# A change to a kernel

A Trainium2 kernel in raw Bass. Each change is traced through the code before it is run; then its result is given, and at the end why.

## The kernel

This version passes the check below. Parts that the changes do not touch are left out, as marked.

~~~python
import numpy as np
import concourse.bass as bass
from concourse import mybir
from contextlib import ExitStack
F32 = mybir.dt.float32
BF16 = mybir.dt.bfloat16
I32 = mybir.dt.int32
ALU = mybir.AluOpType
ACT = mybir.ActivationFunctionType
AX = mybir.AxisListType.X
ds = bass.ds
P = 128
N, E, H = 6250, 100000, 128
TYPES, RELS, BASES = 4, 64, 8
# ... lines 15 to 17 left out
NW = -(-N // P) + 1
NP = NW * P
LASTW, LASTN = N // P, N % P
EC = -(-E // P)
LAST_EC = E - (P - 1) * EC
SPARE = EC - LAST_EC
# ... lines 24 to 31 left out
DT = -(-EC // G) * G
DG = DT // G
SLOTS_D = P * DT
assert EC + NW - 1 <= TILES
BUCKETS = TYPES * NW
REAL = TYPES * (NW - 1)
CHUNK = REAL // 2
VG = -(-(EC + REAL - 1) // G)
VT = VG * G
COLS = 4
KG = -(-EC // COLS)
BATCH = 4
PF, SF = 6, 2
F_SRC, F_SRCT, F_KEYB, F_KEY, F_REL, F_WEIGHT = range(6)
SW = H + 2
HW = H + 4
LAG0 = 3
BATCH_TILES = 16
STEPS = TILES // BATCH_TILES
assert STEPS * BATCH_TILES == TILES and 2 * RELS == P
EARLY, EARLIER = 36, 12
MANY = 4 * P
CHUNKS = [(w, min(w + 8, NW)) for w in range(0, NW, 8)]
# ... lines 55 to 60 stand in the diff
FIELD_ROWS = DT // FIELD_CHUNKS
FIELDS = (F_KEY, F_SRCT, F_REL, F_WEIGHT)
HALF = TILES // 2
assert FIELD_ROWS * FIELD_CHUNKS == DT and FIELD_ROWS <= P
REG_DVE, REG_PE, REG_SP = 32, 64, 96
PLACES, NEEDED, FREED = DG + VG, DG + VG + TILES, DG + VG + TILES + GROUPS
def bcast_mid(ap, n):
    return ap.unsqueeze(1).to_broadcast([ap.shape[0], n, ap.shape[1]])
def bcast_last(ap, n):
    return ap.unsqueeze(2).to_broadcast([ap.shape[0], ap.shape[1], n])
class Scope:
    def __init__(self, nc, name):
        self.nc, self.name, self.ctx, self.work, self.sems = nc, name, ExitStack(), ExitStack(), []
# ... lines 74 to 94 left out
def chained(engine, semaphore):
    count = [0]
    def link(instruction):
        count[0] += 1
        instruction.then_inc(semaphore, 1)
        engine.wait_ge(semaphore, count[0])
    return link
def wait(engine, semaphore, value):
    if not isinstance(value, int) or value > 0:
        engine.wait_ge(semaphore, value)
# ... lines 105 to 110 left out
def for_groups(engine, stages, ring=R, groups=GROUPS):
    lags = [lag for lag, _ in stages]
    iters = groups // ring
# ... lines 114 to 120 left out
    with engine.Fori(1, iters - 1) as i:
        for r in range(ring):
            step(ring * i + r, i, r)
    for k in range(ring * (iters - 1), groups + max(lags)):
        step(k, k // ring, k % ring)
def each_group(stages, groups, ring):
    lags = [lag for lag, _ in stages]
    for k in range(min(lags), groups + max(lags)):
        for lag, stage in stages:
            if 0 <= k - lag < groups:
                stage(k - lag, (k - lag) % ring)
def gather_groups(pool, ring, freed, gathered, parts, groups=GROUPS):
    for g in range(groups):
        slot = g % ring
        wait(pool, freed, g - ring + 1)
# ... lines 136 to 146 left out
def bring_windows(pool, q, parts):
    def bring(w, z, first):
        wait(pool, q["turned"], w - 1)
# ... lines 150 to 156 left out
def norm_vector(v, link, q, X, Y, tmp, st, n, relu=True):
    link(v.tensor_reduce(st[:, 0, :], X[:, :, :], AX, ALU.add))
    link(v.tensor_scalar(st[:, 0, :], st[:, 0, :], 1.0 / H, None, ALU.mult))
    v.tensor_tensor(Y[:, :, :], X[:, :, :], bcast_last(st[:, 0, :], H), ALU.subtract).then_inc(q["centred"], 1)
# ... lines 161 to 164 left out
    link(v.reciprocal(st[:, 1, :], st[:, 2, :]))
    link(v.tensor_tensor(Y[:, :, :], Y[:, :, :], bcast_last(st[:, 1, :], H), ALU.mult))
    if relu:
        link(v.tensor_scalar(Y[:, :, :], Y[:, :, :], 0.0, None, ALU.max))
def norm_scalar(act, q, Y, tmp, st, n):
    act.wait_ge(q["centred"], 2 * n + 1)
    act.activation(tmp[:, :, :], Y[:, :, :], ACT.Square).then_inc(q["squared"], 1)
    act.wait_ge(q["centred"], 2 * n + 2)
    act.activation(st[:, 2, :], st[:, 1, :], ACT.Sqrt).then_inc(q["squared"], 1)
def load_nodes(sp, X, x, loaded):
# ... lines 175 to 185 stand in the diff
        self.own = place(2 * COLS * n).rearrange("p (z c) -> p z c", z=2) if together else None
        self.hot, self.used, self.counted, self.totalled, self.firsts, self.based, self.pieced, self.ranked, self.owned, self.picked = (
            s.sem(f"{name}_{x}") for x in ("hot", "used", "counted", "totalled", "firsts", "based", "pieced", "ranked", "owned", "picked"))
    def columns(self, k):
        return range(COLS * k, min(COLS * (k + 1), EC))
# ... lines 191 to 197 stand in the diff
            c0, n = columns[0], len(columns)
            numbers = self.numbers if i < KG else self.K["iota"][:, 0:self.n]
            v.tensor_tensor(self.hot_of(i, 0, n).rearrange("p (c b) -> p c b", b=self.n), bcast_last(self.bucket[:, c0:c0 + n], self.n),
                            bcast_mid(numbers, n), ALU.is_equal).then_inc(self.hot, 1)
        else:
            for j, c in enumerate(columns):
                o = v.tensor_scalar(self.hot_of(i, j), self.K["iota_b"][:, 0:self.n], self.bucket[:, c:c + 1], None, ALU.is_equal)
            o.then_inc(self.hot, 1)
    def count(self, pe, k):
        pe.wait_ge(self.hot, k + 1)
        h, q, n = k // QH, k % QH, len(self.columns(k))
        row = self.K["slide"][:, QH - 1 - q:2 * QH - 1 - q]
        for j in range(n):
            m = pe.matmul(self.count_bank[0:QH, h * self.n:(h + 1) * self.n], row, self.hot_of(k, j),
# ... lines 212 to 218 stand in the diff
        for h in range(2):
            m = pe.matmul(self.total, self.K["ones"][0:QH, :], self.counts[:, h, :], start=(h == 0), stop=(h == 1))
        m.then_inc(self.totalled, 1)
    def base(self, pe, b, first):
        wait(pe, self.pieced, b - 1)
        at = self.base_banks[b % 2][0:QR, 0:self.n]
        for h in range(2):
            pe.matmul(at, self.K["rows_before"][0:QH, 2 * b + h, :], self.counts[:, h, :], start=(h == 0), stop=False)
        pe.matmul(at, self.K["ones"][0:1, 0:QR], first[0:1, :], start=False, stop=True).then_inc(self.based, 1)
    def cut(self, v, link, b):
        v.wait_ge(self.based, b + 1)
        wait(v, self.pieced, b)
        link(v.tensor_copy(self.whole, self.base_banks[b % 2][0:QR, 0:self.n]))
        link(v.tensor_tensor(self.whole, self.whole, self.K["masks"][0:QR, 0:1].to_broadcast([QR, self.n]), ALU.bitwise_and))
        v.tensor_copy(self.pieces[:, b, :], self.whole).then_inc(self.pieced, 1)
    def slots(self, pe, k):
        pe.wait_ge(self.hot, KG + k + 1)
        pe.wait_ge(self.pieced, k // QB + 1)
        wait(pe, self.owned if self.together else self.picked, k - 1)
        n = len(self.columns(k))
        chosen = self.K["choose"][:, k % QB:k % QB + 1].to_broadcast([QR, P])
        for first in range(0, n, self.per):
            count = min(self.per, n - first)
            bank = self.psum[k % 2][first // self.per][:, 0:count * self.n]
            def columns_from(j):
                return bank[:, (j - first) * self.n:].rearrange("p (c b) -> p c b", b=self.n)
            pe.matmul(columns_from(first), chosen, bcast_mid(self.pieces[:, k // QB, :], count), start=True, stop=False)
            for j in range(first + count - 1):
                at = max(j + 1, first)
                pe.matmul(columns_from(at), self.K["ones_b"][:, :], bcast_mid(self.hot_of(KG + k, j), first + count - at),
                          start=False, stop=False)
            m = pe.matmul(bank, self.K["before_b"][:, :], self.hot_of(KG + k, first, count), start=False, stop=True)
        m.then_inc(self.ranked, 1)
        pe.nop().then_inc(self.used, 1)
    def pick(self, v, k, rows):
        v.wait_ge(self.ranked, k + 1)
        columns = self.columns(k)
        if self.together:
            c0, n = columns[0], len(columns)
            own = self.own[:, k % 2, 0:n * self.n]
            wait(v, self.picked, k - 1)
            v.tensor_tensor(own, self.hot_of(KG + k, 0, n), self.psum[k % 2][0][:, 0:n * self.n], ALU.mult).then_inc(self.owned, 1)
            v.wait_ge(self.owned, k + 1)
            v.tensor_reduce(self.slot[:, c0:c0 + n], own.rearrange("p (c b) -> p c b", b=self.n), AX, ALU.add).then_inc(self.picked, 1)
        else:
            for j, c in enumerate(columns):
                at = self.psum[k % 2][j // self.per][:, (j % self.per) * self.n:(j % self.per + 1) * self.n]
                o = v.tensor_tensor_reduce(self.hot_of(KG + k, j), self.hot_of(KG + k, j), at,
                                           1.0, 0.0, ALU.mult, ALU.add, self.slot[:, c:c + 1])
            o.then_inc(self.picked, 1)
        if k % BATCH == BATCH - 1 or k == KG - 1:
            v.wait_ge(self.picked, k + 1)
            rows(COLS * (k // BATCH) * BATCH, min(COLS * (k + 1), EC))
def prologue(nc, A, D, K, region):
    with Scope(nc, "pro") as s:
        flat_region = region[:, :, :].rearrange("p b c -> p (b c)")
        taken = [0]
        def view(n):
            taken[0] += n
            assert taken[0] <= (BUCKETS + 1) * SW
            return flat_region[:, taken[0] - n:taken[0]]
        src, dst, typ, rel = (view(EC).bitcast(I32) for _ in range(4))
        weight, bucket_d, slot_d = view(EC), view(EC), view(EC)
        at_zero = taken[0]
        zero = view(DT * PF)
        zero_s = view(TILES * SF)
        view(max(0, NW * H - DT * PF - TILES * SF))
        tmp_flat = flat_region[:, at_zero:at_zero + NW * H]
        tmp = tmp_flat.rearrange("p (w h) -> p w h", w=NW)
        wini, keyi, keyi_s = (view(EC).bitcast(I32) for _ in range(3))
        hot_d = view(4 * COLS * BUCKETS // 2).bitcast(BF16).rearrange("p (z c) -> p z c", z=4)
        counted = view(2 * VT + 3 * DG)
        total, first, u1, tb, c3 = (view(BUCKETS) for _ in range(5))
        ntd, endd, offd = view(NW), view(NW), view(NW)
# ... lines 293 to 295 left out
        tcol, tlast, passed_w = view(VT), view(DG), view(TP)[0:NW, :]
        inti, group = view(VT).bitcast(I32), view(VG).bitcast(I32)
# ... lines 298 to 305 left out
        wa, wb = (after_norm(TYPES * SW).rearrange("p (t c) -> p t c", c=SW) for _ in range(2))
        bias = after_norm(TYPES * SW).rearrange("p (t c) -> p t c", c=SW)
        after_norm(2 * TP - 3 * TYPES * SW)
        hot_s = after_norm(4 * COLS * NW // 2).bitcast(BF16).rearrange("p (z c) -> p z c", z=4)
        tcol_s, passed_s = (flat_x[0:NW, n * TP:(n + 1) * TP] for n in range(2))
        assert 2 * TP <= late[0]
        bucket_s, slot_s = after_norm(EC), after_norm(EC)
        oa = after_norm(2 * TYPES * SW).rearrange("p (z c) -> p z c", z=2)
        hT = after_norm(2 * P).rearrange("p (z c) -> p z c", z=2)
        payd = K["slots"][:, 0:EC, :]
        pays = K["pays"]
        row_d, row_s = s.sb("row_d", [P, EC], I32), K["row_s"]
        spare_d, spare = s.sb("spare_d", [P, SPARE]), s.sb("spare", [P, SPARE])
        rowi, tilei = s.sb("rowi", [P, COLS * BATCH], I32), s.sb("tilei", [P, COLS * BATCH], I32)
        rowf, tilef = s.sb("rowf", [P, COLS * BATCH]), s.sb("tilef", [P, COLS * BATCH])
        cols = s.sb("cols", [P, 8])
        nti, nt, end, off = s.sb("nti", [P, NW], I32), s.sb("nt", [P, NW]), s.sb("end", [P, NW]), s.sb("off", [P, NW])
        masks = s.sb("masks_f", [P, 4])
        K["masks"] = s.sb("masks", [P, 1], I32)
        K.update({n: s.sb(n, [P, P], BF16) for n in ("ones_b", "before_b")})
        K["slide"], K["choose"] = s.sb("slide", [P, 2 * QH - 1], BF16), s.sb("choose", [QR, QB], BF16)
        K["rows_before"] = view(2 * BLOCKS * QR)[0:QH, :].rearrange("p (b r) -> p b r", r=QR)
        group_of = s.sb("group_of", [P, QR])
        piece = s.sb("piece", [P, 3])
        bank = s.ps("bank", [P, 8, 512])
# ... lines 331 to 342 stand in the diff
        half = TYPES * SW // 2
        ptr, pa, pb = bank[:, 6:8, :], bank[:, 0:2, :], bank[:, 2:4, :]
        taba = D["tab_src"].rearrange("(w p t) c -> w p (t c)", p=P, t=TYPES)
        block = s.block()
        def counted_with(w):
            return range(min(16 * w, KG), min(16 * (w + 1), KG))
# ... lines 349 to 354 stand in the diff
            for p0, p1 in ((0, 112), (112, P - 1)):
                engine.dma_start(t[p0:p1, :], a[p0 * EC:p1 * EC].rearrange("(p c) -> p c", c=EC)).then_inc(semaphore, 16)
            engine.dma_start(t[P - 1:P, 0:LAST_EC], a[(P - 1) * EC:E].rearrange("(p c) -> p c", p=1)).then_inc(semaphore, 16)
        @block.sync
        def _(sp):
            sp.wait_ge(q["cleared"], 1)
            edge_array(sp, dst, A["dst"], q["loaded_d"])
            edge_array(sp, src, A["src"], q["loaded_r"])
            edge_array(sp, rel, A["edge_type_64"], q["loaded_r"])
            sp.wait_ge(q["patterned"], 1)
# ... lines 365 to 370 left out
            for t in range(TYPES):
                sp.dma_start(wa[:, t, 0:H], A["L0_gnn_W1"][t, 0:H, :]).then_inc(q["w_loaded"], 16)
                sp.dma_start(wb[:, t, 0:H], A["L0_gnn_W1"][t, H:2 * H, :]).then_inc(q["w_loaded"], 16)
                sp.dma_start(wa[:, t, H:H + 1], A["L0_gnn_attn_w"][t, 0:H].rearrange("(p a) -> p a", a=1)).then_inc(q["w_loaded"], 16)
                sp.dma_start(wb[:, t, H:H + 1], A["L0_gnn_attn_w"][t, H:2 * H].rearrange("(p a) -> p a", a=1)).then_inc(q["w_loaded"], 16)
            for t in range(TYPES):
                sp.dma_start(bias[:, t, 0:H], A["L0_gnn_b1"][t:t + 1, :].to_broadcast([P, H])).then_inc(q["w_loaded"], 16)
                sp.dma_start(bias[:, t, H:H + 1], A["L0_gnn_attn_b"][t:t + 1].rearrange("(a b) -> a b", a=1).to_broadcast([P, 1])).then_inc(q["w_loaded"], 16)
            sp.wait_ge(q["tabled"], 1)
            sp.dma_start(D["tile_of"], regs[REG_DVE:REG_DVE + 1, VT:VT + TILES].bitcast(F32)).then_inc(q["tiles_out"], 16)
            for w in range(NW):
                sp.wait_ge(q["pa_out"], w + 1)
# ... lines 383 to 385 left out
            sp.wait_ge(q["tiles_out"], 16)
            for z in range(2):
                sp.wait_ge(K["scattered"][z], 16 * (EC // 2))
            sp.dma_start(K["slots"][:, :, :], D["slots_d"][0:SLOTS_D, :].rearrange("(p t) f -> p t f", t=DT)).then_inc(q["slots_in"], 16)
            sp.wait_ge(q["slots_in"], 16)
        @block.gpsimd
        def _(pool):
            link = chained(pool, q["pool"])
            pool.iota(K["iota"][:, :], [[1, K["iota"].shape[1]]], base=0, channel_multiplier=0,
                      allow_small_or_imprecise_dtypes=True).then_inc(q["iota"], 1)
            pool.iota(K["pid"][:, :], [[0, 1]], base=0, channel_multiplier=1,
                      allow_small_or_imprecise_dtypes=True).then_inc(q["iota"], 1)
# ... lines 398 to 402 left out
            pool.iota(spare[:, :], [[P, SPARE]], base=SLOTS + P - 1, channel_multiplier=0,
                      allow_small_or_imprecise_dtypes=True).then_inc(q["iota"], 1)
            pool.iota(c3, [[TYPES, NW], [1, TYPES]], base=1, channel_multiplier=0,
                      allow_small_or_imprecise_dtypes=True).then_inc(q["iota"], 1)
            pool.iota(tcol, [[1, VT]], base=0, channel_multiplier=0, allow_small_or_imprecise_dtypes=True).then_inc(q["iota"], 1)
            pool.iota(tlast, [[G, DG]], base=G - 1, channel_multiplier=0,
                      allow_small_or_imprecise_dtypes=True).then_inc(q["iota"], 1)
            pool.iota(group_of[:, :].rearrange("p (a b) -> p a b", a=3), [[0, 3], [1, QB]], base=0, channel_multiplier=0,
                      allow_small_or_imprecise_dtypes=True).then_inc(q["iota"], 1)
            pool.wait_ge(q["iota"], 7)
# ... lines 413 to 416 left out
            o.then_inc(q["triangles"], 1)
            pool.wait_ge(q["zeroed"], 32)
            pool.wait_ge(q["paid"], 3)
            for c in range(EC):
                if c % (COLS * BATCH) == 0:
                    pool.wait_ge(q["rows_d"], c // (COLS * BATCH) + 1)
# ... lines 423 to 428 left out
        def _(act):
# ... lines 430 to 444 left out
            def turned(w):
                z = w % 2
                act.wait_ge(q["turned"], w + 1)
                wait(act, q["pb_done"], w - 1)
                act.activation(hT[:, z, :], ptr[:, z, 0:P], ACT.Copy).then_inc(q["copied"], 1)
            def source_rows(w):
                z = w % 2
                act.wait_ge(q["pa_done"], w + 1)
                wait(act, stored_a[z], (w - z) * 8)
                act.activation(oa[:, z, :].rearrange("p (a c) -> p a c", a=2), pa[:, :, 0:half], ACT.Copy).then_inc(q["pa_out"], 1)
            turned(0)
            for w in range(NW):
                if w + 1 < NW:
                    turned(w + 1)
                source_rows(w)
        @block.vector
        def _(v):
            link = chained(v, q["dve"])
            for t, value in ((src, NP), (dst, NP), (typ, 0), (rel, 0)):
                v.memset(t[:, LAST_EC:EC], value)
            link(v.memset(weight[:, LAST_EC:EC], 0.0))
# ... lines 466 to 469 left out
            v.wait_ge(q["iota"], 2)
            link(v.tensor_scalar(K["ident"][:, :], K["iota"][:, 0:P], K["pid"][:, 0:1], None, ALU.is_equal))
            v.tensor_scalar(piece[:, 0:1], K["pid"][:, 0:1], 0.0, None, ALU.is_ge)
            v.tensor_scalar(piece[:, 1:2], K["pid"][:, 0:1], float(QB), None, ALU.is_ge)
            link(v.tensor_scalar(piece[:, 2:3], K["pid"][:, 0:1], float(2 * QB), None, ALU.is_ge))
# ... lines 475 to 478 left out
            v.tensor_copy(K["masks"][:, :], masks[:, 3:4])
            v.tensor_copy(K["ident_b"][:, :], K["ident"][:, :])
            v.tensor_scalar(K["before_b"][:, :], K["iota"][:, 0:P], K["pid"][:, 0:1], None, ALU.is_gt)
            v.memset(K["slide"][:, :], 0.0)
            link(v.tensor_copy(K["iota_b"][:, :], K["iota"][:, 0:BUCKETS]))
            link(v.memset(K["slide"][:, QH - 1:QH], 1.0))
            link(v.tensor_tensor(K["choose"][:, :], K["ident"][0:QR, 0:QB], K["ident"][0:QR, QB:2 * QB], ALU.add))
            link(v.tensor_tensor(K["choose"][:, :], K["choose"][:, :], K["ident"][0:QR, 2 * QB:QR], ALU.add))
            v.wait_ge(q["loaded_d"], 16 * 6)
            v.tensor_scalar(wini, dst, 7, None, ALU.logical_shift_right)
# ... lines 489 to 496 stand in the diff
            link(v.tensor_copy(total, D_.total))
            by_type = total.rearrange("p (w t) -> p w t", t=TYPES)
            link(v.tensor_reduce(ntd, by_type, AX, ALU.add))
            link(v.tensor_tensor_scan(endd, ntd, K["ones"][:, 0:NW], 0.0, ALU.add, ALU.mult))
            link(v.tensor_tensor(offd, endd, ntd, ALU.subtract))
            starts = first.rearrange("p (w t) -> p w t", t=TYPES)
            link(v.tensor_copy(starts[:, :, 0], offd))
            for t in range(1, TYPES):
                link(v.tensor_tensor(starts[:, :, t], starts[:, :, t - 1], by_type[:, :, t - 1], ALU.add))
            v.nop().then_inc(D_.firsts, 1)
            D_.hots(v, KG)
            D_.cut(v, link, 0)
            v.wait_ge(q["loaded_r"], 16 * 9)
            v.scalar_tensor_tensor(payd[:, :, F_SRCT].bitcast(I32), src, float(TYPES), typ, ALU.mult, ALU.add).then_inc(q["paid"], 1)
            v.scalar_tensor_tensor(payd[:, :, F_KEYB], bucket_d, float(P), keyi, ALU.mult, ALU.add).then_inc(q["paid"], 1)
            link(v.tensor_scalar(spare_d[:, :], wini[:, LAST_EC:EC], float(NW), None, ALU.is_equal))
            link(v.tensor_tensor(spare_d[:, :], spare_d[:, :], spare[:, :], ALU.mult))
            def rows_of(slot, row, done, tiles):
                def rows(c0, c1):
                    n = c1 - c0
                    at = slot[:, c0:c1]
                    if c1 > LAST_EC:
                        d0 = max(c0, LAST_EC)
                        link(v.tensor_tensor(slot[:, d0:c1], slot[:, d0:c1], spare_d[:, d0 - LAST_EC:c1 - LAST_EC], ALU.add))
# ... lines 521 to 525 left out
                    v.scalar_tensor_tensor(row[:, c0:c1], rowf[:, 0:n], float(tiles), tilef[:, 0:n], ALU.mult, ALU.add).then_inc(done, 1)
                return rows
            rows = rows_of(slot_d, row_d, q["rows_d"], DT)
            D_.hots(v, KG + 1)
            for k in range(KG):
                if k % QB == QB // 2 and k // QB + 1 < BLOCKS:
                    D_.cut(v, link, k // QB + 1)
                if k + 2 < KG:
                    D_.hots(v, KG + k + 2)
                D_.pick(v, k, rows)
            link(v.tensor_tensor(u1, first, total, ALU.add))
            link(v.tensor_copy(inti[:, 0:BUCKETS], u1))
            link(v.tensor_scalar(inti[:, 0:BUCKETS], inti[:, 0:BUCKETS], 7, None, ALU.logical_shift_right))
            link(v.tensor_copy(tb, inti[:, 0:BUCKETS]))
            link(v.tensor_copy(ntd, tb.rearrange("p (w t) -> p w t", t=TYPES)[:, :, TYPES - 1]))
            v.tensor_tensor(endd, ntd, K["iota"][:, 1:NW + 1], ALU.add)
# ... lines 542 to 548 stand in the diff
                v.tensor_scalar(passed_u[:, c, :], tcol[0:CHUNK, :], cols[0:CHUNK, c:c + 1], None, ALU.is_ge)
                v.tensor_scalar(passed_t[:, c, :], tlast[0:CHUNK, :], cols[0:CHUNK, 2 + c:3 + c], None, ALU.is_ge)
            v.tensor_scalar(passed_o, tlast[0:NW - 1, :], cols[0:NW - 1, 5:6], None, ALU.is_ge)
            v.tensor_scalar(passed_w[:, :], tcol[0:NW, 0:TP], cols[0:NW, 4:5], None, ALU.is_ge).then_inc(q["passed"], 1)
            v.wait_ge(q["table"], 1)
            for h in range(2):
                v.tensor_scalar(K["tile_win"][0:1, 0, h * (TP // 2):(h + 1) * (TP // 2)], bank[0:1, 6 + h, 0:TP // 2], float(NW - 1), None, ALU.min)
            v.wait_ge(q["zeroed"], 32)
            link(v.tensor_copy(bt.rearrange("p (h c) -> p h c", h=2), bank[:, 0:2, 0:VT // 2]))
            link(v.tensor_tensor(tau, tcol, bt, ALU.subtract))
            link(v.tensor_scalar(tau, tau, float(DT - 1), None, ALU.min))
# ... lines 560 to 566 left out
            link(v.tensor_scalar(group[REG_SP:REG_SP + 1, :], fours(inti, REG_SP)[:, :, G - 1], 2, None, ALU.logical_shift_right))
            v.tensor_scalar(regs[REG_SP:REG_SP + 1, DG:DG + VG], group[REG_SP:REG_SP + 1, :], 1.0, None, ALU.add)
            v.tensor_scalar(K["negoff"][:, :], bt, -float(P), None, ALU.mult)
            v.memset(K["keep"][:, 0:1], 0.0)
            v.tensor_tensor(K["keep"][:, 1:VT], bt[:, 1:VT], bt[:, 0:VT - 1], ALU.is_equal)
            of_pair, last_of = wv[:, 0:TP], bt[:, 0:DG]
            link(v.tensor_tensor(of_pair.rearrange("p (h c) -> p h c", h=2), tcol[:, 0:TP].rearrange("p (h c) -> p h c", h=2),
                                 bank[:, 6:8, 0:TP // 2], ALU.subtract))
            link(v.tensor_tensor(last_of, tlast, bank[:, 3, 0:DG], ALU.add))
            link(v.tensor_scalar(last_of, last_of, float(TILES - 1), float(G), ALU.min, ALU.add))
            link(v.tensor_tensor(tlast, tlast, bank[:, 2, 0:DG], ALU.add))
            link(v.tensor_scalar(inti[:, 0:DG], tlast, float(G), None, ALU.add))
# ... lines 579 to 584 left out
            link(v.tensor_scalar(group[REG_SP:REG_SP + 1, 0:GROUPS],
                                 inti[REG_SP:REG_SP + 1, 0:TILES].rearrange("a (g j) -> a g j", j=G)[:, :, G - 1], 2, None, ALU.logical_shift_right))
            link(v.tensor_scalar(regs[REG_SP:REG_SP + 1, NEEDED:NEEDED + GROUPS], group[REG_SP:REG_SP + 1, 0:GROUPS], 1.0, None, ALU.add))
            v.nop().then_inc(q["tabled"], 1)
            v.tensor_scalar(wini, src, 7, None, ALU.logical_shift_right)
# ... lines 590 to 595 left out
            v.memset(bias[:, :, H + 1:SW], 0.0).then_inc(q["w_cleared"], 1)
            link(v.tensor_copy(bucket_s, wini))
            link(v.tensor_copy(S_.numbers, K["iota"][:, 0:NW]))
            v.wait_ge(q["paid_s"], 1)
            v.nop().then_inc(q["normed"], 1)
            def target_rows(w):
                if w == 0:
                    v.wait_ge(q["w_loaded"], 16 * 6 * TYPES)
                    v.wait_ge(q["w_cleared"], 1)
                v.wait_ge(q["pb_done"], w + 1)
                v.tensor_tensor(flat(region[:, TYPES * w + 1:TYPES * w + 1 + TYPES, :]).rearrange("p (a c) -> p a c", a=2),
                                bias[:, :, :].rearrange("p (a t) c -> p a (t c)", a=2), pb[:, :, 0:half], ALU.add).then_inc(q["pb_out"], 1)
            rows = rows_of(slot_s, row_s, q["rows_s"], TILES)
            for w in range(NW):
                if w == COUNTING:
                    S_.take_counts(v)
                    v.wait_ge(S_.totalled, 1)
                    link(v.tensor_copy(off[:, :], S_.total))
                    link(v.tensor_scalar(nti[:, :], off[:, :], float(P - 1), None, ALU.add))
# ... lines 615 to 618 left out
                    link(v.tensor_scalar(off[:, :], off[:, :], float(P), None, ALU.mult))
# ... lines 620 to 622 left out
                    S_.hots(v, KG)
                    S_.hots(v, KG + 1)
                for k in counted_with(w):
                    S_.hots(v, k)
                target_rows(w)
                for k in ranked_with(w):
                    if k + 2 < KG:
                        S_.hots(v, KG + k + 2)
                    S_.pick(v, k, rows)
            v.nop().then_inc(q["ends"], 1)
            v.wait_ge(q["cols"], 2)
            link(v.tensor_copy(cols[0:NW, 4:5], bank[0:NW, 7, 0:1]))
            n = K["iota"].shape[1]
            for first_t in range(0, TP, n):
                width = min(n, TP - first_t)
                o = v.tensor_scalar(tcol_s[:, first_t:first_t + width], K["iota"][0:NW, 0:width], float(first_t), None, ALU.add)
            link(o)
            v.tensor_scalar(passed_s, tcol_s, cols[0:NW, 4:5], None, ALU.is_ge).then_inc(q["passed"], 1)
            v.wait_ge(q["table"], 2)
            for h in range(2):
# ... lines 643 to 650 stand in the diff
            D_.base(pe, 0, first)
            for k in range(KG):
                if k % QB == QB // 4 and k // QB + 1 < BLOCKS:
                    D_.base(pe, k // QB + 1, first)
                D_.slots(pe, k)
            pe.wait_ge(q["ends"], 1)
            for n, row in enumerate((u1, tb)):
                for c in range(2):
                    pe.matmul(bank[0:CHUNK, 4, 2 * n + c:2 * n + c + 1], row[0:1, c * CHUNK:(c + 1) * CHUNK], K["ones"][0:1, 0:1], start=True, stop=True)
            pe.matmul(bank[0:NW, 4, 5:6], ntd[0:1, :], K["ones"][0:1, 0:1], start=True, stop=True)
            pe.matmul(bank[0:NW, 4, 4:5], endd[0:1, :], K["ones"][0:1, 0:1], start=True, stop=True).then_inc(q["cols"], 1)
            pe.wait_ge(q["passed"], 1)
            pe.matmul(bank[:, 3, 0:DG], K["ones"][0:NW - 1, :], passed_o, start=True, stop=True)
            for h in range(2):
                pe.matmul(bank[:, 6 + h, 0:TP // 2], K["ones"][0:NW - 1, :], passed_w[0:NW - 1, h * (TP // 2):(h + 1) * (TP // 2)], start=True, stop=True)
                for c in range(2):
                    pe.matmul(bank[:, h, 0:VT // 2], K["ones"][0:CHUNK, :], passed_u[:, c, h * (VT // 2):(h + 1) * (VT // 2)], start=(c == 0), stop=(c == 1))
            for c in range(2):
                m = pe.matmul(bank[:, 2, 0:DG], K["ones"][0:CHUNK, :], passed_t[:, c, :], start=(c == 0), stop=(c == 1))
# ... lines 670 to 672 left out
            pe.wait_ge(q["w_cleared"], 1)
            pe.wait_ge(q["w_loaded"], 16 * 6 * TYPES)
            def turn(w):
                wait(pe, q["copied"], w - 1)
                pe.transpose(ptr[:, w % 2, 0:P], hid[:, w, :], K["ident"][:, :]).then_inc(q["turned"], 1)
            def products(w):
                z = w % 2
                pe.wait_ge(q["copied"], w + 1)
                wait(pe, q["pa_out"], w)
                for c in range(2):
                    m = pe.matmul(pa[:, c, 0:half], hT[:, z, :], wa[:, 2 * c:2 * c + 2, :].rearrange("p a c -> p (a c)"), start=True, stop=True)
                m.then_inc(q["pa_done"], 1)
                wait(pe, q["pb_out"], w)
                for c in range(2):
                    m = pe.matmul(pb[:, c, 0:half], hT[:, z, :], wb[:, 2 * c:2 * c + 2, :].rearrange("p a c -> p (a c)"), start=True, stop=True)
                m.then_inc(q["pb_done"], 1)
            turn(0)
            for w in range(NW):
# ... lines 691 to 699 left out
                for k in counted_with(w):
                    S_.count(pe, k)
                for k in ranked_with(w):
                    S_.slots(pe, k)
            pe.wait_ge(q["pa_out"], NW)
            pe.wait_ge(q["pb_out"], NW)
            pe.wait_ge(q["ends"], 2)
            pe.matmul(bank[0:NW, 7, 0:1], end[0:1, :], K["ones"][0:1, 0:1], start=True, stop=True).then_inc(q["cols"], 1)
# ... lines 708 to 711 left out
def load_windows_of(nc, K, side, g, before=0):
    if isinstance(g, int):
        first = max(G * g - before, 0)
        at = slice(first, G * (g + 1))
    else:
        at = ds(g * G - before, G + before)
# ... lines 718 to 721 left out
def edges0(nc, A, D, K, region):
    with Scope(nc, "edge0") as s:
        place = K["x"][:, :, :].rearrange("p w h -> p (w h)")
        used = [0]
        def view(n):
# ... lines 727 to 732 left out
        hot = s.sb("hot", [P, 4, G, P])
# ... lines 734 to 736 left out
        q = {n: s.sem(n) for n in ("counted", "hot", "turned", "copied", "summed", "scored", "hidden", "product", "added",
# ... lines 738 to 768 left out
        def _(v):
            v.memset(hidden[:, :, :, H + 1:H + 2], 1.0).then_inc(q["counted"], 1)
            tile_and_bucket = {}
            def hots(g, slot):
                words = tile_and_bucket[g] = load_registers(mybir.EngineType.DVE, REG_DVE, G * g, G, DT * 256 - 1)
                wait(v, q["product"], g - 3)
                for j in range(G):
                    tile = (words[j] >> 8).with_bounds(min_val=0, max_val=DT - 1)
                    o = v.tensor_scalar(hot[:, slot, j, :], K["iota"][:, 0:P], slots[:, ds(tile, 1), F_KEYB],
                                        K["negoff"][:, G * g + j:G * g + j + 1], ALU.subtract, ALU.is_equal)
                o.then_inc(q["hot"], 1)
# ... lines 780 to 789 left out
        def _(pe):
# ... lines 791 to 793 left out
            def turn_hots(g, slot):
                pe.wait_ge(q["hot"], g + 1)
                wait(pe, q["copied"], g - 1)
                for j in range(G):
                    m = pe.transpose(p_t[:, slot % 2, j * P:(j + 1) * P], hot[:, slot, j, :], K["ident"][:, :])
                m.then_inc(q["turned"], 1)
            def inputs(g, slot):
                values = places_and_buckets.pop(g)
                pe.wait_ge(q["copied"], g + 1)
                wait(pe, q["hidden"], g - 1)
                for j in range(G):
                    place, bucket = values[j].with_bounds(min_val=0, max_val=R0 * G - 1), values[G + j]
# ... lines 806 to 818 left out
        def _(act):
            def copy_hots(g, slot):
                groups = act.value_load(regs[REG_SP:REG_SP + 1, DG + g:DG + g + 1], min_val=1, max_val=DG)
                act.wait_ge(q["turned"], g + 1)
                wait(act, q["summed"], g - 1)
                act.wait_ge(q["tiles_in"], groups)
                act.activation(hotT[:, slot % 2, :], p_t[:, slot % 2, :], ACT.Copy).then_inc(q["copied"], 1)
# ... lines 826 to 838 left out
def middle(nc, A, D, K, region):
# ... lines 840 to 842 left out
    with Scope(nc, "mid") as s:
# ... lines 844 to 848 left out
        place = X[:, :, :].rearrange("p w h -> p (w h)")
        used = [0]
        def view(n, z=1, parts=P):
# ... lines 852 to 903 left out
        def _(sp):
# ... lines 905 to 936 left out
            for z in range(2):
                sp.wait_ge(K["scattered"][2 + z], 16 * (EC // 2))
# ... lines 939 to 942 left out
        def _(pe):
# ... lines 944 to 974 left out
            def turn(b, u):
# ... lines 976 to 983 left out
                m.then_inc(q["turned"], 1)
# ... lines 985 to 1025 left out
        def _(act):
# ... lines 1027 to 1044 left out
            def even(b, u):
                n = width(b)
                act.wait_ge(q["turned"], 6 * b + u + 1)
# ... lines 1048 to 1091 left out
        def _(v):
# ... lines 1093 to 1101 left out
            for h in range(2):
                for c in range(FIELD_CHUNKS):
                    at = h * FIELD_CHUNKS + c
                    wait(v, q["taken"], at - 1)
                    v.tensor_scalar(chosen[at % 2][0:FIELD_ROWS, 0:HALF], tile_of[:, h * HALF:(h + 1) * HALF], float(FIELD_ROWS * c), K["pid"][0:FIELD_ROWS, 0:1],
                                    ALU.subtract, ALU.is_equal).then_inc(q["chosen"], 1)
# ... lines 1108 to 1110 left out
                    o = v.tensor_scalar(ramps[h][:, first:first + n], K["iota"][:, 0:n], float(h * HALF + first), -float(P), ALU.add, ALU.mult)
# ... lines 1112 to 1128 left out
            def relation_hots(n):
                v.wait_ge(relrow_in[n % 4], 32 * (n // 4 + 1))
                wait(v, q["coef_sum"], n - 2)
                v.tensor_scalar(relhot[n % 3], relrow[n % 4], rel_number[:, 0:1], None, ALU.is_equal).then_inc(q["relhot_done"], 1)
# ... lines 1133 to 1151 left out
            def odd(b, u):
                n = width(b)
                v.wait_ge(q["turned"], 6 * b + u + 1)
# ... lines 1155 to 1157 left out
                else:
                    v.tensor_copy(cT[:, 0:n], p_t[0:TYPES, 1, 0:n]).then_inc(q["odd_out"], 1)
# ... lines 1160 to 1215 left out
def edges1(nc, D, K, acc):
    with Scope(nc, "edge1") as s:
# ... lines 1218 to 1250 left out
        def _(act):
# ... lines 1252 to 1275 left out
            def weights(g, slot, turn):
                act.wait_ge(q["turned"], g + 1)
# ... lines 1278 to 1281 left out
        def _(v):
# ... lines 1283 to 1294 left out
            def others(g, slot, turn):
                wait(v, q["score_done"], g - 1)
                v.tensor_tensor(other[:, slot % 2, :, :], bcast_mid(K["iota"][:, 0:P], G),
                                bcast_last(slots[:, ds(g * G, G), 1], P), ALU.not_equal).then_inc(q["other_done"], 1)
# ... lines 1299 to 1303 left out
            def deviations(g, slot, turn):
                z = slot % 2
                v.wait_ge(q["tmax_done"], g + 1)
                wait(v, q["turned"], g - 1)
# ... lines 1308 to 1337 left out
        def _(pe):
# ... lines 1339 to 1349 left out
            def turn_weights(g, slot, turn):
# ... lines 1351 to 1354 left out
                m.then_inc(q["turned"], 1)
# ... lines 1356 to 1363 left out
def norm_by_chunks(v, link, q, X, Y, tmp, st):
    def centre(c):
# ... lines 1366 to 1368 left out
        v.tensor_tensor(Y[:, w0:w1, :], X[:, w0:w1, :], bcast_last(st[:, 0, w0:w1], H), ALU.subtract).then_inc(q["centred"], 1)
# ... lines 1370 to 1374 left out
    def divide(c):
# ... lines 1376 to 1378 left out
        v.scalar_tensor_tensor(Y[:, w0:w1, :], Y[:, w0:w1, :], 0.0, bcast_last(st[:, 1, w0:w1], H), ALU.max, ALU.mult).then_inc(q["normed"], 1)
# ... lines 1380 to 1390 left out
def finish1_tables2(nc, A, D, K, attended, acc):
    X, hid = K["x"], K["h"]
    C = BASES * H
    with Scope(nc, "tab2") as s:
# ... lines 1395 to 1423 left out
        def _(pe):
            pe.wait_ge(q["loaded"], 48)
            def turn(w):
                pe.wait_ge(q["normed"], w // 8 + 1)
                wait(pe, q["copied"], w - 1)
                pe.transpose(p_t[:, w % 2, 0:P], hid[:, w, :], K["ident"][:, :]).then_inc(q["turned"], 1)
            def products(w):
                z = w % 2
                pe.wait_ge(q["copied"], w + 1)
# ... lines 1433 to 1443 left out
        def _(act):
            square, root = roots_by_chunks(act, q, hid, tmp, st)
            def turned(w):
                act.wait_ge(q["turned"], w + 1)
                wait(act, q["product"], w - 1)
                act.activation(hT[:, w % 2, :], p_t[:, w % 2, 0:P], ACT.Copy).then_inc(q["copied"], 1)
# ... lines 1450 to 1469 left out
        def _(v):
# ... lines 1471 to 1480 left out
            for w0, w1 in CHUNKS:
                v.tensor_tensor(hid[:, w0:w1, :], attended[:, w0:w1, 0:H], bcast_last(inv[:, w0:w1], H), ALU.mult).then_inc(q["ready"], 1)
# ... lines 1483 to 1497 left out
def edges2(nc, D, K, acc):
# ... lines 1499 to 1502 left out
    with Scope(nc, "edge2") as s:
# ... lines 1504 to 1529 left out
        def _(v):
            v.wait_ge(q["loaded"], 16)
            def hots(g, slot):
                wait(v, q["product"], g - 1)
                v.tensor_tensor(onehot[:, slot % 2, :, :], bcast_mid(K["iota"][:, 0:P], G),
                                bcast_last(K["pair_key"][:, ds(g * G, G)], P), ALU.is_equal).then_inc(q["onehot_done"], 1)
# ... lines 1536 to 1583 left out
def table_rows(v, q, K, acc, p_y, n):
    w0, w1 = FOURS[n]
    v.wait_ge(q["product"], n + 1)
    v.tensor_tensor(acc[:, w0:w1, :], p_y[:, n % 2, 0:P * (w1 - w0)].rearrange("p (w h) -> p w h", h=H),
                    bcast_last(K["dis"][:, w0:w1], H), ALU.mult).then_inc(q["out"], 1)
def table_products(pe, q, source, hT, wt, p_t, p_y, ident, ready):
    def turn(n):
        w0, w1 = FOURS[n]
        ready(n)
        wait(pe, q["copied"], n - 1)
        for w in range(w0, w1):
            m = pe.transpose(p_t[:, n % 2, (w - w0) * P:(w - w0 + 1) * P], source(n, w), ident[:, :])
        m.then_inc(q["turned"], 1)
    turn(0)
    for n, (w0, w1) in enumerate(FOURS):
        if n + 1 < len(FOURS):
            turn(n + 1)
        pe.wait_ge(q["copied"], n + 1)
# ... lines 1602 to 1610 left out
def finish2_table3(nc, A, D, K, acc):
    X, hid = K["x"], K["h"]
    with Scope(nc, "fin2") as s:
# ... lines 1614 to 1619 left out
        q = {n: s.sem(n) for n in ("dve", "centred", "squared", "varied", "rooted", "normed", "loaded", "turned", "copied", "product", "out", "stored")}
# ... lines 1621 to 1627 left out
        def _(pe):
            pe.wait_ge(q["loaded"], 16)
            table_products(pe, q, lambda n, w: hid[:, w, :], hT, wt, p_t, p_y, K["ident"], lambda n: pe.wait_ge(q["normed"], n // 2 + 1))
        @block.scalar
        def _(act):
            square, root = roots_by_chunks(act, q, hid, tmp, st)
            def turned(n):
                act.wait_ge(q["turned"], n + 1)
                wait(act, q["product"], n - 1)
                width = P * (FOURS[n][1] - FOURS[n][0])
                act.activation(hT[:, n % 2, 0:width], p_t[:, n % 2, 0:width], ACT.Copy).then_inc(q["copied"], 1)
# ... lines 1639 to 1662 left out
def finish3_table3(nc, A, D, K, layer, acc):
    with Scope(nc, f"tab3_{layer}") as s:
# ... lines 1665 to 1670 left out
        q = {n: s.sem(n) for n in ("loaded", "scaled", "turned", "copied", "product", "out", "stored")}
# ... lines 1672 to 1683 left out
        def _(act):
            act.wait_ge(q["loaded"], 32)
            for n, (w0, w1) in enumerate(FOURS):
                act.wait_ge(q["turned"], n + 1)
                wait(act, q["product"], n - 1)
                act.activation(hT[:, n % 2, 0:P * (w1 - w0)], p_t[:, n % 2, 0:P * (w1 - w0)], ACT.Relu, bias=bias[:, 0:1]).then_inc(q["copied"], 1)
        @block.vector
        def _(v):
            def scale(n):
                w0, w1 = FOURS[n]
                wait(v, q["turned"], n - 1)
                v.tensor_tensor(scaled[:, n % 2, 0:H * (w1 - w0)].rearrange("p (w h) -> p w h", h=H), acc[:, w0:w1, :],
                                bcast_last(K["dis"][:, w0:w1], H), ALU.mult).then_inc(q["scaled"], 1)
# ... lines 1697 to 1702 left out
def edges3(nc, A, D, K, layer, acc):
    with Scope(nc, f"edge3_{layer}") as s:
        rows = s.sb("rows", [P, R3 * G, H])
        onehot = s.sb("onehot", [P, 2, G, P])
        psum = s.ps("psum", [P, 2, 512])
        numbers = s.ps("numbers", [P, 512])
# ... lines 1709 to 1742 left out
        def _(v):
            v.tensor_copy(numbers[:, 0:P], K["iota"][:, 0:P]).then_inc(q["numbered"], 1)
            if layer == 1:
                v.wait_ge(q["bias_in"], 16)
                v.tensor_copy(numbers[:, P:P + H], bias[:, :]).then_inc(q["numbered"], 1)
# ... lines 1748 to 1752 left out
                v.tensor_tensor(K["x"][:, :, :], K["x"][:, :, :], bcast_mid(numbers[:, P:P + H], NW), ALU.add).then_inc(q["rows_added"], 1)
            v.wait_ge(q["numbered"], 2 if layer == 1 else 1)
            def hots(g, slot, turn):
                wait(v, q["product"], g - 1)
                v.tensor_tensor(onehot[:, slot % 2, :, :], bcast_last(K["pair_key"][:, ds(g * G, G)], P),
                                bcast_mid(numbers[:, 0:P], G), ALU.is_equal).then_inc(q["onehot_done"], 1)
            def accumulate(g, slot, turn):
                w = load_windows_of(nc, K, 0, g)
                v.wait_ge(q["product"], g + 1)
                for j in range(G):
                    at = flat(acc[:, ds(w[j], 1), :])
                    wait(v, q["added"], G * g + j)
                    v.tensor_tensor(at, at, psum[:, slot % 2, j * P:(j + 1) * P], ALU.add).then_inc(q["added"], 1)
# ... lines 1766 to 1783 left out
def finish_last(nc, out, K, acc):
    X = K["x"]
    with Scope(nc, "last") as s:
# ... lines 1787 to 1797 left out
        def _(v):
            for c, (w0, w1) in enumerate(CHUNKS):
                v.tensor_tensor(acc[:, w0:w1, :], acc[:, w0:w1, :], bcast_last(K["dis"][:, w0:w1], H), ALU.mult).then_inc(q["scaled"], 1)
# ... lines 1801 to 1816 left out
        K = {
            "iota": s.sb("iota", [P, BUCKETS]), "pid": s.sb("pid", [P, 1]), "ones": s.sb("ones", [P, P]), "ident": s.sb("ident", [P, P]),
            "iota_b": s.sb("iota_b", [P, BUCKETS], BF16),
            "ident_b": s.sb("ident_b", [P, P], BF16),
            "regs": s.sb("regs", [P, VG * (2 * G + 1)], I32),
            "dis": s.sb("dis", [P, NW]),
# ... lines 1823 to 1867 left out
~~~

## The check

Each version is built for the chip and then run in the instruction-level simulator with its race detector on. The run must end, and the outputs must be finite and agree with the reference within bounds. A version can fail by a data race, a semaphore race, a deadlock, NaN or inf, wrong values, a read of memory that it has not written, or a refusal by the build. The simulator fills memory that was never written with NaN and refuses most reads of bytes that still belong to an earlier tile.

## Change 1, to the kernel above

~~~diff
--- before.py
+++ after.py
@@ -55,6 +55,8 @@
 FOURS = [(w, min(w + 4, NW)) for w in range(0, NW, 4)]
 QH, QB = KG // 2, 28
 QR = 3 * QB
+WCOLS = 16
+WCHUNKS = -(-EC // WCOLS)
 BLOCKS = KG // QB
 assert QH * 2 == KG and BLOCKS * QB == KG and QR <= P and QH <= P
 FIELD_CHUNKS = 7
@@ -175,11 +177,11 @@
     sp.dma_start(X[:, 0:LASTW, :], x[0:LASTW * P, :].rearrange("(w p) h -> p w h", p=P)).then_inc(loaded, 16)
     sp.dma_start(X[0:LASTN, LASTW, :], x[LASTW * P:N, :]).then_inc(loaded, 16)
 class Ranking:
-    def __init__(self, s, K, name, n, ring, bucket, slot, psum, count_bank, total, base_banks, together, place, numbers=None):
+    def __init__(self, s, K, name, n, ring, bucket, slot, psum, count_bank, total, base_banks, together, place, numbers=None, by_window=False):
         self.K, self.n, self.ring, self.bucket, self.slot, self.psum = K, n, ring, bucket, slot, psum
         self.count_bank, self.total, self.base_banks, self.together = count_bank, total, base_banks, together
         self.per = 512 // n if n > 128 else COLS
-        self.numbers = numbers
+        self.numbers, self.counting = numbers, 1 if by_window else KG
         self.counts = place(2 * n)[0:QH, :].rearrange("p (h n) -> p h n", h=2)
         self.whole = place(n)[0:QR, :].bitcast(I32)
         self.pieces = place(BLOCKS * n // 2)[0:QR, :].bitcast(BF16).rearrange("p (b n) -> p b n", b=BLOCKS)
@@ -191,7 +193,7 @@
     def hot_of(self, i, j, count=1):
         return self.ring[:, i % 4, j * self.n:(j + count) * self.n]
     def hots(self, v, i):
-        wait(v, self.used, i - 3)
+        wait(v, self.used, i - 3 if i < KG else self.counting + i - KG - 3)
         wait(v, self.owned if self.together else self.picked, i - KG - 3)
         columns = self.columns(i % KG)
         if self.together:
@@ -212,7 +214,7 @@
                           start=(q == 0 and j == 0), stop=(q == QH - 1 and j == n - 1))
         m.then_inc(self.used, 1)
     def take_counts(self, v):
-        v.wait_ge(self.used, KG)
+        v.wait_ge(self.used, self.counting)
         v.tensor_copy(self.counts, self.count_bank[0:QH, 0:2 * self.n].rearrange("p (h n) -> p h n", h=2)).then_inc(self.counted, 1)
     def totals(self, pe):
         pe.wait_ge(self.counted, 1)
@@ -331,12 +333,16 @@
         st = bank[:, 5, 0:3 * NW].rearrange("p (a w) -> p a w", a=3)
         names = ("memset", "iota", "made", "cleared", "loaded_d", "loaded_r", "patterned", "zeroed", "keys", "paid", "paid_s", "rows_d", "rows_s",
                  "dve", "pool", "cols", "passed", "table", "tabled", "ends", "x_cleared", "x_loaded", "centred", "squared", "normed",
-                 "w_cleared", "w_loaded", "turned", "copied", "pa_done", "pb_done", "pa_out", "pb_out", "triangles", "slots_in", "tiles_out")
+                 "w_cleared", "w_loaded", "turned", "copied", "pa_done", "pb_done", "pa_out", "pb_out", "triangles", "slots_in", "tiles_out", "window_hot", "window_used", "grouped")
         q = {n: s.sem(n) for n in names}
         stored_a = [s.sem(f"stored_a{z}") for z in range(2)]
         D_ = Ranking(s, K, "d", BUCKETS, hot_d, bucket_d, slot_d, [[bank[:, 2 * z + h, :] for h in range(2)] for z in range(2)],
-                     bank[:, 5, :], bank[:, 4, 0:BUCKETS], [bank[:, 6 + z, :] for z in range(2)], False, view)
+                     bank[:, 5, :], bank[:, 4, 0:BUCKETS], [bank[:, 6 + z, :] for z in range(2)], False, view, None, True)
         assert taken[0] <= REAL * SW
+        flat_h = K["h"][:, :, :].rearrange("p w h -> p (w h)")
+        type_hot = flat_h[:, 0:TYPES * EC // 2].bitcast(BF16).rearrange("p (c t) -> p c t", t=TYPES)
+        by_groups = flat_h[0:NW, TYPES * EC // 2:TYPES * EC // 2 + TYPES * KG].rearrange("p (t g) -> p t g", t=TYPES)
+        group_banks = [(bank[0:NW, 6 + h, 0:TYPES * QH], h) for h in range(2)]
         S_ = Ranking(s, K, "s", NW, hot_s, bucket_s, slot_s, [[bank[:, 4 + z, :]] for z in range(2)],
                      bank[:, 4, :], bank[:, 5, 0:NW], [bank[:, 4 + z, :] for z in range(2)], True, after_norm, bank[:, 5, 256:256 + NW])
         X, hid, regs = K["x"], K["h"], K["regs"]
@@ -349,6 +355,8 @@
         def ranked_with(w):
             n = w - COUNTING
             return range(max(min(6 * n, KG), 0), max(min(6 * (n + 1), KG), 0))
+        def window_hots(c, j=0, count=WCOLS):
+            return hot_d[:, c % 4, j * NW:(j + count) * NW]
         COUNTING = -(-KG // 16)
         assert 6 * (NW - COUNTING) >= KG
         def edge_array(engine, t, a, semaphore):
@@ -489,8 +497,18 @@
             link(v.tensor_scalar(keyi, dst, P - 1, None, ALU.bitwise_and))
             v.nop().then_inc(q["keys"], 1)
             link(v.scalar_tensor_tensor(bucket_d, wini, float(TYPES), typ, ALU.mult, ALU.add))
-            for k in range(KG):
-                D_.hots(v, k)
+            link(v.tensor_copy(slot_d, wini))
+            for t in range(TYPES):
+                v.tensor_scalar(type_hot[:, :, t], typ, float(t), None, ALU.is_equal)
+            for c in range(WCHUNKS):
+                c0, c1 = WCOLS * c, min(WCOLS * (c + 1), EC)
+                wait(v, q["window_used"], c - 3)
+                v.tensor_tensor(window_hots(c, 0, c1 - c0).rearrange("p (c b) -> p c b", b=NW), bcast_last(slot_d[:, c0:c1], NW),
+                                bcast_mid(K["iota"][:, 0:NW], c1 - c0), ALU.is_equal).then_inc(q["window_hot"], 1)
+            v.wait_ge(q["window_used"], WCHUNKS)
+            for at, h in group_banks:
+                o = v.tensor_copy(by_groups[:, :, QH * h:QH * (h + 1)], at.rearrange("p (g t) -> p t g", t=TYPES))
+            o.then_inc(q["grouped"], 1)
             D_.take_counts(v)
             v.wait_ge(q["iota"], 6)
             v.wait_ge(D_.totalled, 1)
@@ -542,7 +560,7 @@
             link(v.tensor_tensor(u1, tb, c3, ALU.add))
             v.nop().then_inc(q["ends"], 1)
             v.wait_ge(q["cols"], 1)
-            v.wait_ge(D_.used, 2 * KG)
+            v.wait_ge(D_.used, KG + 1)
             v.tensor_copy(cols[0:CHUNK, 0:4], bank[0:CHUNK, 4, 0:4])
             link(v.tensor_copy(cols[0:NW, 4:6], bank[0:NW, 4, 4:6]))
             for c in range(2):
@@ -643,8 +661,21 @@
                 v.tensor_scalar(K["tile_win"][0:1, 1, h * (TP // 2):(h + 1) * (TP // 2)], bank[0:1, 6 + h, 0:TP // 2], float(NW - 1), None, ALU.min)
         @block.tensor
         def _(pe):
-            for k in range(KG):
-                D_.count(pe, k)
+            for c in range(WCHUNKS):
+                pe.wait_ge(q["window_hot"], c + 1)
+                for j in range(min(WCOLS, EC - WCOLS * c)):
+                    column = WCOLS * c + j
+                    group = column // COLS
+                    at, h = group_banks[group // QH]
+                    m = pe.matmul(at[:, TYPES * (group - QH * h):TYPES * (group - QH * h + 1)], window_hots(c, j, 1), type_hot[:, column, :],
+                                  start=(column % COLS == 0), stop=(column % COLS == COLS - 1 or column == EC - 1))
+                m.then_inc(q["window_used"], 1)
+            pe.wait_ge(q["grouped"], 1)
+            for h in range(2):
+                for t in range(TYPES):
+                    at = bank[0:QH, 5, h * BUCKETS:(h + 1) * BUCKETS].rearrange("p (w t) -> p w t", t=TYPES)[:, :, t]
+                    m = pe.matmul(at, by_groups[:, t, QH * h:QH * (h + 1)], K["ident"][0:NW, 0:NW], start=True, stop=True)
+            m.then_inc(D_.used, 1)
             D_.totals(pe)
             pe.wait_ge(q["triangles"], 1)
             pe.wait_ge(D_.firsts, 1)
~~~

### Trace

**Step 1. The hunks in order.**
- Constants: `WCOLS = 16`, and `WCHUNKS = -(-EC // WCOLS)`. With EC = 782, WCHUNKS = 49.
- `Ranking.__init__`: new `by_window`; `self.counting` is 1 if set, else KG = 196.
- `hots`: for i >= KG the `used` threshold becomes `self.counting + i - KG - 3`.
- `take_counts`: waits for `used` at `self.counting`.
- Prologue setup: semaphores `window_hot`, `window_used`, `grouped`; D_ built by window; views `type_hot` and `by_groups` in `K["h"]`; `group_banks` in PSUM banks 6 and 7.
- `window_hots`: a view of `hot_d`.
- Vector: the loop of `D_.hots(v, k)` over KG goes; `slot_d`, type hots, 49 window hots and two PSUM copies come in.
- Vector, later: the wait on `D_.used` falls from 2·KG to KG + 1.
- PE: the loop of `D_.count(pe, k)` goes; window matmuls and eight regrouping matmuls come in, with one `D_.used` increment.

**Step 2. Sizes of the new views.** NW = 50, BUCKETS = 200, COLS = 4, QH = 98. One of the four slots of `hot_d` holds 4·200 = 800 bf16, and `window_hots` needs 16·50 = 800. The last chunk has 782 − 768 = 14 columns, or 700. `type_hot` takes fp32 words 0 to 1563 of `flat_h`, and `by_groups` words 1564 to 2347 on 50 partitions, of 50·128 = 6400. `group_banks` use 4·98 = 392 fp32, inside a 512-word bank. Everything fits and the two views are disjoint.

**Step 3. Are the inputs of the window hots written?** `slot_d` is filled by the linked `tensor_copy(slot_d, wini)`. `typ` is already read by the linked `bucket_d` line, behind `v.wait_ge(q["loaded_d"], 16 * 6)`. Which DMA fills `typ` is in lines left out, but that older read relies on the same wait. Padded edges have dst = NP, so their window is 50, which equals no iota value 0 to 49; they are not counted, just as bucket 200 was not before.

**Step 4. Does the window ring hold?** Chunk 0, 1, 2, 3: `wait(v, q["window_used"], c - 3)` is skipped, since values are at most 0. Chunk 4 waits for 1, which chunk 0's last matmul gives, and reuses slot 0. Chunk 48 waits for 45, which chunk 44 gives, and both use slot 0. PE waits `window_hot >= c + 1`, and the type hots precede the first of those on Vector's FIFO queue. The ring closes.

**Step 5. Does PSUM accumulation survive the shared bank?** Columns 0 to 3 go to group 0, with `start` at column 0 and `stop` at column 3; then group 1 opens. Group 98 moves to bank 7. Group 195 has only columns 780 and 781, and stops through `column == EC - 1`. Only one group is open at a time in a bank, and the Trainium skill's PSUM page says the opening matmul clears written bits of the bank's quadrants but not data. Finished groups therefore keep their sums. Operands are bf16 [128, 50] and [128, 4], output [50, 4]: legal.

**Step 6. Regrouping.** Vector waits for `window_used >= 49` and copies each bank as [50, 4, 98] into `by_groups`; `grouped` rises on the second copy. PE then multiplies [50, 98] by the identity [50, 50] into bank 5, every fourth column, for each t and h. Row q, column h·200 + 4w + t receives the count of group 98h + q, which is the layout `take_counts` copies. All 400 columns are written. The last matmul raises `D_.used` to 1, and `take_counts` waits for 1. Banks 6 and 7 are read before `grouped`, and `base` writes them only after `firsts`, so this order is closed too.

**Step 7. The `used` thresholds.** `slots` adds one per group, so the total is 1 + 196 = 197, and `v.wait_ge(D_.used, KG + 1)` agrees. For i = KG + 4 the threshold is 1 + 4 − 3 = 2, which means `slots(0)` has finished. For S_, counting is KG, so the expression is i − 3 as before. `used` was converted consistently.

**Step 8. Is the other semaphore of the removed loop converted?** Each call of `hots` ends in `o.then_inc(self.hot, 1)`. The removed loop gave 196 of these for D_. The removed `count` waited on `hot` at k + 1, and went with it. One more wait remains, in the printed `slots`:

`pe.wait_ge(self.hot, KG + k + 1)`

No hunk touches it. The new window hots increment `q["window_hot"]`, a different semaphore from `self.hot`, and the regrouping matmuls increment only `D_.used`.

**Step 9. Values of `D_.hot` by hand.** After the counting phase `D_.hot` is 0. Vector runs `D_.hots(v, KG)`: 1. After `cut(0)` it runs `D_.hots(v, KG + 1)`: 2. In the loop, k = 0 runs `D_.hots(v, KG + 2)`: 3, whose thresholds (`used` at 0, `picked` at −1) are both skipped. Then `D_.pick(v, 0, rows)` does `v.wait_ge(self.ranked, 1)`.

PE runs `D_.base(pe, 0, first)`, then `D_.slots(pe, 0)`, which waits for `D_.hot >= 197`. The value is 3. `ranked` is raised only by the matmul after this wait, so Vector stays at `ranked >= 1` and PE at `hot >= 197`. Even if every remaining call ran, D_ would have only 196 increments (i from KG to 2·KG − 1), one short of the first threshold. No schedule resolves it.

**Step 10. What else might come first?** Whether lines left out touch `K["h"]` in the counting phase cannot be seen. Printed uses of `hid` come later: `turn` reads it behind the norm phase. New operands look legal: fp32 matmul inputs in SBUF, PSUM read and written as fp32, DVE outputs in SBUF. Nothing printed gives an earlier fault.

**Step 11. Weighing.** The counting rewrite itself looks sound in layout, bits and `used` counts. The certain fault is the stale `hot` threshold in `slots`, now KG too high for D_. The forecast is a deadlock between PE and Vector at D_'s first ranking group.

Verdict before the run: it deadlocks (chance of passing: 3 in 100).

### Result

The version deadlocked.

~~~text
DeadlockException: Deadlock detected!
simulate(): machine quiescent with 18 timeline(s) still parked — deadlock:
  core 0 I-237: parked on SemWait { wait: SyncWait { sync_type: semaphore, id: 159, ant_name: Some("pro_rows_d"), wait_mode: sem_ge_imm, wait_value: Some(1), wait_reg: None }, receive_overhead_ns: 8 }
  core 0 I-2685: parked on SemWait { wait: SyncWait { sync_type: semaphore, id: 156, ant_name: Some("pro_keys"), wait_mode: sem_ge_imm, wait_value: Some(2), wait_reg: None }, receive_overhead_ns: 8 }
  core 0 I-3182: parked on SemWait { wait: SyncWait { sync_type: semaphore, id: 196, ant_name: Some("pro_d_ranked"), wait_mode: sem_ge_imm, wait_value: Some(1), wait_reg: None }, receive_overhead_ns: 7 }
[cut]
~~~

## Trying a fix

Steps 8 and 9 found this: I-3182, parked on `pro_d_ranked` at 1, is Vector's first `pick`. I-237 on `pro_rows_d` at 1 is Pool downstream; `pro_keys` at 2 is likely downstream. PE's own wait is not in the printed part before the cut.

~~~diff
--- before.py
+++ after.py
@@ -183,4 +183,5 @@
         self.per = 512 // n if n > 128 else COLS
         self.numbers, self.counting = numbers, 1 if by_window else KG
+        self.hot_before = 0 if by_window else KG
         self.counts = place(2 * n)[0:QH, :].rearrange("p (h n) -> p h n", h=2)
         self.whole = place(n)[0:QR, :].bitcast(I32)
@@ -235,5 +236,5 @@
         v.tensor_copy(self.pieces[:, b, :], self.whole).then_inc(self.pieced, 1)
     def slots(self, pe, k):
-        pe.wait_ge(self.hot, KG + k + 1)
+        pe.wait_ge(self.hot, self.hot_before + k + 1)
         pe.wait_ge(self.pieced, k // QB + 1)
         wait(pe, self.owned if self.together else self.picked, k - 1)
~~~

`slots(k)` of `D_` now waits for `hot` at k + 1, which `hots(v, KG + k)` gives; `S_` still waits at KG + k + 1. The four ring slots remain guarded by `used` and `picked`. The ranking values are now exercised for the first time after the new count, so a wrong layout or a conflicting left-out use of `K["h"]` could appear. The recount in steps 5 to 7 holds, so passing is likely. Chance of passing: 85 in 100.

The patched version passed the check.

The run confirms that the new threshold frees the ranking and that the counts built by window pass the check; the patched version was not run on a chip. It is a cure: `hot_before` is 0 for `D_` and KG for `S_`, matching the increments made before each ranking. Nothing of the change is given up. The link from `pro_keys` at 2 to this fault rests on left-out lines, and the try says likely.

## Why change 1 failed

The deciding rule, that a wait can pass only if its semaphore receives that many increments, comes from the code. Before the change, the loop `for k in range(KG): D_.hots(v, k)` supplied the 196 increments that KG stands for in `slots`. A chip would hang too (not run): the Trainium skill's page on debugging hangs names unsatisfiable semaphore waits as a cause.

The trace in hindsight. The right cause was reached, and step 9 decided it.

Two details are wrong. Step 8 says "Each call of `hots` ends in `o.then_inc(self.hot, 1)`": only the branch without `together` does, while the other ends in `ALU.is_equal).then_inc(self.hot, 1)`. D_ has `together` False, so its count of 196 stands. Step 7 says that `used` at 2 means `slots(0)` has finished, but that increment sits on `pe.nop()`, and the Trainium skill's PSUM page says a nop's increment can fire while the matmul is in flight; the wait on `picked` in `hots` is what shows that `slots(0)` is done.

Step 2 took the shape of `K["h"]` as a guess (50·128), and steps 3 and 10 rested on left-out lines for `typ` and for uses of `K["h"]`. The patched version keeps the same views and window counting, so the check found no second fault there.

To carry over. When a change moves a phase's work off a shared helper, list every semaphore that helper incremented and recompute each remaining absolute threshold on each of them; here `used` was converted and `hot` was not.
